# A change to a kernel

A Trainium2 kernel in Tile. Each change is traced through the code before it is run; then its result is given, and at the end why.

## The inputs

From the reference program:

~~~python
kernel_name = 'mk_adj_ffn_d2_adj_256_47e885'
~~~

The reference program's inputs, by name, type and shape:

~~~text
x: float32 [4096, 256]
adj: float32 [4096, 4096]
L0_gnn_gcn_w: float32 [256, 256]
L0_gnn_gcn_b: float32 [256]
L0_gnn_ln_g: float32 [256]
L0_gnn_ln_b: float32 [256]
L0_gnn_w_in: float32 [256, 1024]
L0_gnn_conv_w: float32 [512, 4]
L0_gnn_conv_b: float32 [512]
L0_gnn_w_xp: float32 [512, 48]
L0_gnn_w_dt: float32 [16, 512]
L0_gnn_b_dt: float32 [512]
L0_gnn_A_log: float32 [512, 16]
L0_gnn_D_skip: float32 [512]
L0_gnn_w_out: float32 [512, 256]
L0_ffn_gate_w: float32 [256, 8]
L0_ffn_gate_b: float32 [8]
L0_ffn_W1: float32 [8, 256, 512]
L0_ffn_b1: float32 [8, 512]
L0_ffn_W2: float32 [8, 512, 256]
L0_ffn_b2: float32 [8, 256]
L1_gnn_W_proj: float32 [256, 256]
L1_gnn_b_proj: float32 [256]
L1_gnn_W_gcn: float32 [256, 256]
L1_gnn_b_gcn: float32 [256]
L1_ffn_router_w1: float32 [256, 128]
L1_ffn_router_b1: float32 [128]
L1_ffn_router_w2: float32 [128, 6]
L1_ffn_router_b2: float32 [6]
L1_ffn_expert_w1: float32 [6, 256, 256]
L1_ffn_expert_b1: float32 [6, 256]
L1_ffn_expert_w2: float32 [6, 256, 256]
L1_ffn_expert_b2: float32 [6, 256]
L1_ffn_expert_w3: float32 [6, 256, 256]
L1_ffn_expert_b3: float32 [6, 256]
~~~

## The kernel

This version passes the check below. Parts that the changes do not touch are left out, as marked.

~~~python
from contextlib import ExitStack
import concourse.bass as bass
import concourse.tile as tile
from concourse import mybir
from concourse.bass import ds
from concourse.masks import make_identity, make_upper_triangular
from concourse._compat import with_exitstack
F32 = mybir.dt.float32
BF16 = mybir.dt.bfloat16
I32 = mybir.dt.int32
AF = mybir.ActivationFunctionType
ALU = mybir.AluOpType
AX = mybir.AxisListType
PSUM = bass.MemoryType.PSUM
DRAM = bass.MemoryType.DRAM
P = 128
CW = 512
TPC = CW // P
TR = 256
# ... lines 20 to 25 left out
def kernel_body(ctx: ExitStack, tc: tile.TileContext, out: bass.AP, **a):
    nc = tc.nc
    x, adj, adjT = a["x"], a["adj"], a["adjT"]
    N, D = x.shape
    DB = D // P
    NT = N // P
    NC = N // CW
    DI = a["L0_gnn_w_out"].shape[0]
    MB = DI // P
    NS = a["L0_gnn_A_log"].shape[2]
    R = a["L0_gnn_w_dt"].shape[0]
    KC = a["L0_gnn_conv_w"].shape[2]
    E0 = a["L0_ffn_gate_w"].shape[2]
    HB = a["L0_ffn_b1"].shape[2]
    E1 = a["L1_ffn_router_w2"].shape[1]
    def tokens(ap, c):
        return ap[c * CW:(c + 1) * CW, :].rearrange("(t p) d -> p t d", p=P)
    const = ctx.enter_context(tc.tile_pool(name="const", bufs=1))
# ... lines 44 to 47 left out
    mhalf = const.tile([P, NT // 2], F32, name="mhalf")
    nc.gpsimd.memset(mhalf, -0.5)
    cmax = const.tile([1, NC], F32, name="cmax")
    x1d = [dram.tile([CW, D], F32, name=f"x1d{c}") for c in range(NC)]
    def load(pool, src, name, eng=None):
        t = pool.tile(list(src.shape), F32, name=name)
        (eng or nc.sync).dma_start(t, src)
        return t
    def load_bcast(pool, vec, name):
        t = pool.tile([P, vec.shape[1]], F32, name=name)
        nc.sync.dma_start(t, vec.to_broadcast([P, vec.shape[1]]))
        return t
    def layernorm(src, dst, scalar=False):
        T = src.shape[1]
        st = small.tile([P, T, 6], F32, name="ln_st")
        mv = small.tile([P, T, 2], F32, name="ln_mv")
        rs = small.tile([P, T], F32, name="ln_rs")
        for t in range(T):
# ... lines 66 to 68 left out
        nc.gpsimd.tensor_tensor(rs, rs, mhalf[:, :T], ALU.pow)
        if scalar:
            nm = small.tile([P, T], F32, name="ln_nm")
            nc.vector.scalar_tensor_tensor(nm, mv[:, :, 0], -1.0, rs, ALU.mult, ALU.mult)
        for t in range(T):
# ... lines 74 to 83 left out
    def transpose_chunk(psum, tag, src, evac):
        for k in range(DB):
            ps = psum.tile([P, CW], F32, name="ps_tr", tag=tag)
# ... lines 87 to 89 left out
    def router(ps, bias_b, E, rev, renorm, oh, wv, pool):
        T = ps.shape[1]
        lg = pool.tile([P, T, E], F32, name=f"rt_lg{T}")
        nc.vector.tensor_tensor(lg, ps, bias_b.unsqueeze(1).to_broadcast([P, T, E]), ALU.add)
        sh = [P, T, E]
        red = pool.tile([P, T, 6], F32, name=f"rt_red{T}")
        def col(i):
            return red[:, :, i:i + 1]
# ... lines 98 to 103 stand in the diff
        nc.vector.tensor_tensor(p, lg, col(1).to_broadcast(sh), ALU.mult)
        hots = [oh[:, :, 0, :], oh[:, :, 1, :]]
        q = p
        for i in range(2):
            best = col(2 + i)
            nc.vector.tensor_reduce(best, q, AX.X, ALU.max)
            nc.vector.tensor_tensor(hots[i], q, best.to_broadcast(sh), ALU.is_equal)
            nc.vector.tensor_tensor(hots[i], hots[i], rev, ALU.mult)
            nc.vector.tensor_reduce(col(4), hots[i], AX.X, ALU.max)
            nc.vector.tensor_tensor(hots[i], rev, col(4).to_broadcast(sh), ALU.is_equal)
# ... lines 114 to 119 stand in the diff
            nc.vector.tensor_tensor(col(3), col(3), col(2), ALU.subtract)
            nc.scalar.activation(col(4), col(3), AF.Exp)
            nc.vector.tensor_scalar(col(5), col(4), 1.0, None, ALU.add)
            nc.vector.reciprocal(wv[:, :, 0:1], col(5))
            nc.vector.tensor_tensor(wv[:, :, 1:2], col(4), wv[:, :, 0:1], ALU.mult)
    def layer_T(psum, tag, xT, w, func, bias, dst, kb, mb):
        for m in range(mb):
            ps = psum.tile([P, CW], F32, name="ps_lt", tag=tag)
            for k in range(kb):
                nc.tensor.matmul(
                    ps, w[:, k, m * P:(m + 1) * P], xT[:, k, :], start=(k == 0), stop=(k == kb - 1)
# ... lines 131 to 138 left out
    class Dispatch:
        def __init__(self, pool, E, name, batches, c0=0):
            self.E, self.pool, self.name, self.T, self.c0 = E, pool, name, batches, c0
            self.t0 = [sum(batches[:b]) for b in range(len(batches))]
            self.NT = NT = sum(batches)
            self.K = 2 * NT * P // TR + E - 1
            self.wv = pool.tile([P, NT, 2], F32, name=f"{name}_wv")
            self.hi = pool.tile([P, 2 * NT], F32, name=f"{name}_hi")
            self.lo = None
            self.row = {}
            self.xd = dram.tile([NT * P, D], F32, name=f"{name}_xd")
            self.S = 1 << (NT // TPC - 1).bit_length()
            self.ys = dram.tile([2 * self.S * CW + self.K * TR, D], F32, name=f"{name}_ys")
            self.count = pool.tile([P, 1, E], F32, name=f"{name}_count")
            self.start()
            self.sent = []
            self.oh = []
            for T in sorted(set(batches), reverse=True):
                n = batches.count(T)
                t = pool.tile([P, n, 2 * T + 1, E], BF16, name=f"{name}_oh{T}")
                nc.gpsimd.memset(t[:, :, :1, :], 0.0)
                self.oh += [t[:, b] for b in range(n)]
            self.rev = pool.tile([P, max(batches), E], F32, name=f"{name}_rev")
            nc.vector.tensor_scalar(
                self.rev, iota[:, :E].unsqueeze(1).to_broadcast([P, max(batches), E]),
                -1.0, float(E), ALU.mult, ALU.add,
            )
            self.group = pool.tile([P, NT, 2], BF16, name=f"{name}_group")
            for i in range(2):
                nc.vector.tensor_scalar(
                    self.group[:, :, i], iota[:, :NT], float(i * self.S * TPC), None, ALU.add
                )
        def start(self):
            nc.vector.tensor_scalar(
# ... lines 173 to 185 stand in the diff
            if (2 * G + 1) * E <= CW:
                tot = ps[:, G * E:]
            else:
                tot = psum.tile([P, CW], F32, name="ps_pl1", tag=tag)
            nc.tensor.matmul(
                ps[:, :G * E], tri, oh[:, 1:, :].rearrange("p g e -> p e g"),
                start=True, stop=True,
            )
# ... lines 194 to 199 stand in the diff
                flat, onesf[:, :1].to_broadcast([P, E * (G + 1)]), tot[:, :(G + 1) * E], 0.0,
                ALU.mult, ALU.add,
            )
            from_ = pool.tile([P, E, 1], F32, name="pl_from")
            nc.vector.tensor_tensor(
                from_, self.count.rearrange("p o e -> p e o"), at[:, :, :1], ALU.subtract
            )
            nc.vector.tensor_tensor(at, at, from_.to_broadcast([P, E, G + 1]), ALU.add)
            nc.vector.tensor_copy(self.count, at[:, :, G:].rearrange("p e o -> p o e"))
            one = at[:, :, :G]
# ... lines 210 to 215 stand in the diff
            nc.vector.tensor_tensor(
                one, one, oh[:, 1:, :].rearrange("p g e -> p e g"), ALU.mult
            )
            nc.vector.tensor_reduce(row, one.rearrange("p e g -> p g e"), AX.X, ALU.add)
            nc.vector.tensor_copy(rowi, row)
            nc.vector.tensor_scalar(loi, rowi, P - 1, None, ALU.bitwise_and)
            nc.vector.tensor_scalar(rowi, rowi, P.bit_length() - 1, None, ALU.arith_shift_right)
            nc.vector.tensor_copy(row, loi)
# ... lines 224 to 235 stand in the diff
            self.C = F * TR // P
            self.xd = dp.xd if xd is None else xd
            pool = dp.pool
            self.src = pool.tile([P, self.C], I32, name=f"{name}_src")
            self.dst = pool.tile([P, self.C], I32, name=f"{name}_dst")
# ... lines 241 to 251 stand in the diff
            base = small.tile([P, E], F32, name="tb_base", bufs=1)
            coef = small.tile([P, 1, E], F32, name="tb_coef", bufs=1)
            tmp = tp.tile([P, F, E], F32, name="tb_tmp", bufs=1)
            ge = tp.tile([P, F, E + 1], F32, name="tb_ge", bufs=1)
            ex = tp.tile([P, F], F32, name="tb_ex", bufs=1)
            slot = tp.tile([P, F, 2], F32, name="tb_slot", bufs=1)
# ... lines 258 to 265 left out
            if other is not None:
                nc.vector.tensor_tensor(nt, nt, other.used[:, :E], ALU.subtract)
# ... lines 268 to 283 left out
            if other is not None:
                nc.vector.scalar_tensor_tensor(
                    coef[:, 0, :], other.used[:, :E], 2.0, coef[:, 0, :], ALU.mult, ALU.add
# ... lines 287 to 291 left out
            )
            nc.vector.scalar_tensor_tensor(
                slot[:, :, 0], ge[:, :, E], -float(2 * SPAN), slot[:, :, 0], ALU.mult, ALU.add
# ... lines 295 to 301 stand in the diff
                eq = hots((P, 3, S, C))
                hot = eq[:, 2]
                nc.vector.tensor_tensor(
                    hot, slots, dp.hi[:, g0:g0 + S].unsqueeze(2).to_broadcast([P, S, C]),
                    ALU.is_equal,
                )
                nc.scalar.activation(eq[:, 0], hot, AF.Identity, scale=part1)
                nc.vector.tensor_tensor(
# ... lines 310 to 320 stand in the diff
            t4 = tp.tile([P, C], F32, name="tb_t4", bufs=1)
            no = tp.tile([P, C], F32, name="tb_no", bufs=1)
            tok = tp.tile([P, C], F32, name="tb_tok", bufs=1)
            nc.vector.tensor_copy(inv, ps[:, :2 * C].rearrange("p (a c) -> p a c", a=2))
            nc.vector.tensor_copy(grp, inv[:, 1, :])
            nc.vector.tensor_scalar(grp, grp, dp.S * TPC - 1, None, ALU.bitwise_and)
# ... lines 327 to 332 left out
            yield
            self.bias = []
            for n, b in enumerate(biases):
                bk = dp.pool.tile([P, b.shape[2], F], F32, name=f"{name}_b{n}")
                for m in range(b.shape[2]):
# ... lines 338 to 343 left out
                self.bias.append(bk)
# ... lines 345 to 352 left out
            nc.vector.tensor_scalar(inv[:, 1, :], iota[:, :C], float(P), part1, ALU.mult, ALU.add)
            nc.vector.tensor_scalar(
                inv[:, 1, :], inv[:, 1, :],
                float(2 * dp.S * CW + self.c0 * TR + TPC - 1), None, ALU.add,
# ... lines 357 to 366 left out
            yield
# ... lines 368 to 374 left out
        def put(self, k, yk):
            dp = self.dp
            for j in range(TR // P):
# ... lines 378 to 387 left out
                dp.sent.append(s_)
# ... lines 389 to 394 left out
    class Route:
        def __init__(self, dp, psum, tags, pool, fm, source, hidden, w, bias_b):
            self.dp, self.psum, self.tags, self.pool = dp, psum, tags, pool
            self.source, self.hidden, self.w, self.bias_b = source, hidden, w, bias_b
            self.ps = {}
            self.fm = fm
        def prepare(self, b):
            dp, E = self.dp, self.dp.E
            xn = self.pool.tile([P, TPC, D], F32, name="xn_r")
            c = dp.c0 + b
            layernorm(self.source[:, c * TPC:(c + 1) * TPC, :], xn)
            xT = self.pool.tile([P, DB, CW], F32, name="xnT_r", tag="fm", bufs=self.fm)
# ... lines 407 to 410 left out
            xT = self.hidden(xT)
# ... lines 412 to 417 left out
        def choose(self, b):
            dp, E = self.dp, self.dp.E
            logits = self.ps.pop(b)[:, :TPC * E].rearrange("p (t e) -> p t e", e=E)
            dp.choose(b, logits, self.bias_b, True, small)
            dp.place(b, self.psum, self.tags[2], small)
            dp.one_hot(b)
    def expert_tiles(jobs, psum, pool, weights, bias_out, layers, kb_out, also=None):
        ps_h, ps_o, ps_t = psum
        def finish(dp, k, w, bk, hT):
            ps = ps_o.tile([P, 2, D], F32, name="ps_y")
            for j in range(2):
                for m in range(kb_out):
                    nc.tensor.matmul(
                        ps[:, j, :], hT[:, m, j * P:(j + 1) * P], w[:, m, :],
# ... lines 432 to 436 left out
        def layer(w, xT, mb, func, bias, name):
            hT = pool.tile([P, mb, TR], F32, name=name)
            for mm in range(mb // 2):
                ps = ps_h.tile([P, 2, TR], F32, name="ps_h")
                for j in range(2):
                    m = 2 * mm + j
                    for d in range(DB):
                        nc.tensor.matmul(
                            ps[:, j, :], w[:, d, m * P:(m + 1) * P], xT[:, d, :],
                            start=(d == 0), stop=(d == DB - 1),
                        )
                    nc.scalar.activation(hT[:, m, :], ps[:, j, :], func, bias=bias[:, m])
            return hT
        def tile_of(dp, k, prev):
# ... lines 451 to 454 left out
            for n, (src, shape) in enumerate(weights):
                w = pool.tile(shape, F32, name=f"wk{n}", bufs=3)
                nc.sync.dma_start(w, src(e))
                ws.append(w)
            bk = pool.tile([P, D], F32, name="bk", bufs=3)
            nc.sync.dma_start(bk, bias_out[ds(e, 1), :].to_broadcast([P, D]))
            ps = ps_t.tile([P, DB, TR], F32, name="ps_xt")
            for d in range(DB):
# ... lines 463 to 466 left out
            hT = pool.tile([P, DB, TR], F32, name="xkT")
            nc.vector.tensor_copy(hT, ps)
            for n, (mb, func) in enumerate(layers):
                hT = layer(ws[n], hT, mb, func, dp.bias[n][:, :, k:k + 1], f"hk{n}")
                if n == 0 and prev is not None:
                    finish(*prev)
            return dp, k, ws[-1], bk, hT
# ... lines 474 to 479 left out
    def combine(dp, pool, c, src, dst, parts=1):
        T = TPC // parts
        yg = [pool.tile([P, TPC, D], F32, name="yg", bufs=3) for _ in range(2)]
        for t0 in range(0, TPC, T):
            for i in range(2):
                r0 = (i * dp.S + c) * CW
                rows = dp.ys[r0:r0 + CW, :].rearrange("(p t) d -> p t d", t=TPC)
                ld = nc.sync.dma_start(yg[i][:, t0:t0 + T, :], rows[:, t0:t0 + T, :])
                for o in dp.sent[-4:]:
                    after(ld, o)
        for t0 in range(0, TPC, T):
            for t in range(t0, t0 + T):
# ... lines 492 to 497 left out
            yield
    r0 = ctx.enter_context(tc.tile_pool(name="route0", bufs=1))
    big = ctx.enter_context(tc.tile_pool(name="big", bufs=1))
# ... lines 501 to 506 stand in the diff
        wp = s1.enter_context(tc.tile_pool(name="w_gnn0", bufs=1))
        w1p = s1.enter_context(tc.tile_pool(name="work1", bufs=1))
        w2p = s1.enter_context(tc.tile_pool(name="work2", bufs=2))
        adp = s1.enter_context(tc.tile_pool(name="adj0", bufs=3))
        ps_y = s1.enter_context(tc.tile_pool(name="ps_y", bufs=2, space=PSUM, reuse_waits="tile"))
        ps_pt = s1.enter_context(tc.tile_pool(name="ps_pt", bufs=1, space=PSUM, reuse_waits="tile"))
        ps_a = s1.enter_context(tc.tile_pool(name="ps_a", bufs=1, space=PSUM, reuse_waits="tile"))
        ps_m = s1.enter_context(tc.tile_pool(name="ps_m", bufs=1, space=PSUM, reuse_waits="tile"))
        def adjacency(r0, j4):
            at = adp.tile([P, 4, HW], F32, name="at")
            nc.sync.dma_start(
                at,
                adjT[j4 * 4 * P:(j4 + 1) * 4 * P, r0:r0 + HW].rearrange("(j p) i -> p j i", p=P),
            )
            return at
        HW = CW // 2
        ats = []
        for c in range(NC):
            sl = xl[:, c * TPC:(c + 1) * TPC, :]
            nc.sync.dma_start(sl, tokens(x, c))
            if 0 < c < 4:
                ats.append(adjacency(0, c - 1))
# ... lines 529 to 540 left out
        dp = Dispatch(r0, E0, "d0", [NT // 2, 2 * TPC, 2 * TPC])
        xd0 = dram.tile([N // 2, D], F32, name="d0_xdf")
        part0 = [
            Part(dp, "d0f", FIRST0, full=True, xd=xd0), Part(dp, "d0r", dp.K - FIRST0, FIRST0)
        ]
        sums, nmean, ssq, dev, shift0 = (
            r0.tile([P, NT], F32, name=f"x1_{n}") for n in ("sum", "mean", "ssq", "dev", "shift")
        )
        lgs = r0.tile([P, NT, E0], F32, name="lgs")
        junk = ra.tile([P, D], F32, name="junk")
        H = MB // 2
        GS = NS // 2
        STEPS = H * 2 * GS
# ... lines 554 to 562 left out
        def propagation(c):
            halves = psts[c] = []
            for r0 in range(c * CW, c * CW + CW, HW):
                pt = ps_pt.tile([P, DB, HW], F32, name="pt", tag="pt")
                for j4 in range(NT // 4):
                    at = ats.pop(0) if ats else adjacency(r0, j4)
                    for jj in range(4):
                        j = 4 * j4 + jj
                        for k in range(DB):
                            nc.tensor.matmul(
                                pt[:, k, :], xl[:, j, k * P:(k + 1) * P], at[:, jj, :],
                                start=(j == 0 and k == 0), stop=(j == NT - 1 and k == DB - 1),
                            )
                        yield
                pts = w1p.tile([P, DB, HW], F32, name="pts", bufs=2)
                nc.scalar.copy(pts, pt)
                halves.append(pts)
                yield True
        class Front:
# ... lines 582 to 597 left out
            def __init__(self, c):
                self.c = c
                self.pts = psts.pop(c)
                self.h = w1p.tile([P, TPC, D], F32, name="h", tag="h")
                self.st = small.tile([P, TPC, 6], F32, name="ln_st")
                self.mv = small.tile([P, TPC, 2], F32, name="ln_mv")
                self.rs = small.tile([P, TPC], F32, name="ln_rs")
                self.nm = small.tile([P, TPC], F32, name="ln_nm")
                self.ps, self.psy = {}, {}
            def at(self, i, plan=None):
# ... lines 608 to 610 left out
            def psum(self, key, shape=(P, CW)):
# ... lines 612 to 652 left out
            def do_turned(self, k):
                if k == 0:
                    self.hT = w1p.tile([P, DB, CW], F32, name="hT", tag="hT")
# ... lines 656 to 754 left out
        class Tail:
            def __init__(self, c, hh, kept=None, slow=False):
                self.c, self.hh, self.kept = c, hh, kept
                self.xr = None
                self.todo = [lambda: self.product(0), lambda: self.product(1), self.put]
                if slow:
                    self.todo.insert(2, lambda: None)
            rest = []
            @staticmethod
            def step(tails):
                while Tail.rest:
                    Tail.rest.pop()()
                if tails:
                    tails[0].todo.pop(0)()
                    if len(tails) > 1 and tails[1].xr is None:
                        tails[1].fetch()
                    if not tails[0].todo:
                        tails.pop(0)
# ... lines 773 to 779 left out
                    self.y = adp.tile([P, 4, HW], F32, name="at")
                    nc.sync.dma_start(self.y, self.kept[:, :, self.hh * HW:(self.hh + 1) * HW])
            def product(self, j):
                if self.xr is None:
                    self.fetch()
                if j == 0:
                    self.ps = ps_pt.tile([P, 2, D], F32, name="ps_out", tag="pt")
# ... lines 787 to 792 left out
            def put(self):
# ... lines 794 to 801 left out
                Tail.rest.append(self.squares)
# ... lines 803 to 812 left out
        class Norm:
            def __init__(self, c):
                self.c = c
# ... lines 816 to 828 left out
            def fetch(self):
                self.x = w1p.tile([P, TPC, D], F32, name="xn0", tag=("h", "hT")[self.c % 2])
                nc.sync.dma_start(self.x, tokens(x1d[self.c], 0))
            def normal(self):
# ... lines 833 to 839 left out
                if self.c < NC // 2:
                    nc.sync.dma_start(tokens(xd0, self.c), self.x)
            def turn(self):
                self.ps = []
                for k in range(DB):
                    ps = ps_m.tile([P, CW], F32, name="ps_xnT", tag=f"m{k}")
# ... lines 846 to 849 left out
                    self.ps.append(ps)
            def logits(self):
                xT = w1p.tile([P, DB, CW], F32, name="xnT0", tag="tmp")
                for k in range(DB):
                    nc.scalar.copy(xT[:, k, :], self.ps[k])
                ps = self.ps_l = ps_m.tile([P, TPC, E0], F32, name="ps_lg", tag="m1")
                for t in range(TPC):
                    for k in range(DB):
                        nc.tensor.matmul(
                            ps[:, t, :], xT[:, k, t * P:(t + 1) * P], gate_w[:, k, :],
                            start=(k == 0), stop=(k == DB - 1),
                        )
# ... lines 862 to 869 stand in the diff
            nm = Norm(c)
# ... lines 871 to 877 stand in the diff
                self.ps, self.xr = {}, []
            def fetch(self):
                for hh in range(2):
                    t = w1p.tile([P, 2, D], F32, name="xr", tag="pts", bufs=2)
                    nc.sync.dma_start(t, tokens(x, NC - 1)[:, 2 * hh:2 * hh + 2, :])
                    self.xr.append(t)
            def first(self, hh):
                self.ps[hh] = (ps_pt, ps_a)[hh].tile(
                    [P, 2, D], F32, name=f"ps_out{hh}", tag=("pt", "d2")[hh]
# ... lines 887 to 894 left out
            def add(self, hh, m):
                for j in range(2):
                    o = hh * HW + j * P
                    nc.tensor.matmul(
                        self.ps[hh][:, j, :], self.y[:, m, o:o + P], w_out[:, m, :],
                        start=(m == 0 and j == 0), stop=(m == MB - 1 and j == 1),
                    )
            def norm(self):
# ... lines 903 to 909 stand in the diff
                    for j in range(2):
                        nc.vector.bn_stats(st[:, t0 + j, :], self.ps[hh][:, j, :])
                        nc.vector.bn_aggr(mv[:, t0 + j, :], st[:, t0 + j, :])
# ... lines 913 to 918 left out
                    xn = adp.tile([P, 4, HW], F32, name="at")
                    for j in range(2):
                        nc.scalar.activation(
                            xn[:, j, :], self.ps[hh][:, j, :], AF.Identity,
                            bias=shift0[:, s0 + j:s0 + j + 1], scale=dev[:, s0 + j:s0 + j + 1],
                        )
                    nc.sync.dma_start(tokens(dp.xd, c)[:, t0:t0 + 2, :], xn[:, :2, :])
                    ps_t = (ps_m if hh == 0 else ps_a).tile(
                        [P, DB, HW], F32, name="ps_xnT7", tag=("m0", "d0")[hh]
                    )
                    for k in range(DB):
                        for j in range(2):
# ... lines 931 to 937 stand in the diff
                            nc.tensor.matmul(
                                ps_l[:, t0 + j, :], xT[:, k, j * P:(j + 1) * P], gate_w[:, k, :],
                                start=(k == 0), stop=(k == DB - 1),
                            )
                    done = nc.scalar.copy(lgs[:, s0:s0 + 2, :], ps_l[:, t0:t0 + 2, :])
                for hh in range(2):
# ... lines 944 to 949 stand in the diff
                self.half, r = divmod(i, 2 * GS)
                self.g, self.mi = divmod(r, 2)
                self.m = 2 * self.half + self.mi
                self.f = fronts[c]
                self.paired = c < NC - 1
            def inputs(self, prev):
                if self.mi == 0:
                    self.bb = w2p.tile([P, 2, CW], F32, name="bb")
                    self.cb = w2p.tile([P, 2, CW], F32, name="cb")
# ... lines 959 to 967 left out
            def decay(self, j):
                n = 2 * self.g + j
                last = self.c == NC - 1 and self.i > 20
                tag = banks.pop(0)
                if not last or tag != "d2":
                    banks.append(tag)
                else:
                    tag = banks.pop(0)
                    banks.append(tag)
# ... lines 977 to 998 left out
            def total(self):
                f, m = self.f, self.m
                if self.g == 0:
                    f.psy[m] = ps_y.tile([P, CW], F32, name="psy", tag="psy")
                    nc.tensor.matmul(
                        f.psy[m], dD[:, m, :], f.us[:, m, :], start=True, stop=False
                    )
                last = 0 if self.paired else 1
                for j in range(last + 1):
                    nc.tensor.matmul(
                        f.psy[m], ident, self.hc[:, j, :],
                        start=False, stop=(self.g == GS - 1 and j == last),
                    )
            def gate(self):
                f, m = self.f, self.m
                if self.g == GS - 1:
                    u = f.us[:, m, :]
                    nc.vector.tensor_tensor(u, f.psy.pop(m), f.zs[:, m, :], ALU.mult)
# ... lines 1017 to 1019 left out
        }):
            pe, dve = [PE_STEP] * STEPS, [DVE_STEP] * STEPS
            for i, names in [*Front.PLAN.items(), *Front.EARLY.items()]:
                for name in names:
                    pe[i % STEPS] += PE_COST.get(name.split()[0], 0.0)
                    dve[i % STEPS] += DVE_COST.get(name.split()[0], 0.0)
            pieces = [0] * STEPS
            for i, k in FILLED.items():
                pe[i] += k * PIECE
            for _ in range(2 * NT + 2 - sum(FILLED.values())):
                i = min(range(STEPS), key=lambda i: pe[i] - PE_RATIO * dve[i])
# ... lines 1031 to 1033 left out
            def advance(k=1, wait=False):
                while k > 0:
                    k -= 1
                    if next(prop, None) and wait:
# ... lines 1038 to 1040 left out
            advance(NT + 1)
# ... lines 1042 to 1058 left out
            gate_b = load_bcast(const, a["L0_ffn_gate_b"], "gate_b")
# ... lines 1060 to 1073 left out
            advance(NT + 1)
            fr.do_gcn(1)
            prop, left = propagation(1), 2 * NT + 2 - late
            for i in range(9, STEPS):
                fr.at(i, Front.EARLY)
                fr.at(i)
                k = min(FILL.get(i, 0), left)
# ... lines 1081 to 1086 stand in the diff
                if n == 0:
                    cur = Step(0, 0)
                    cur.inputs(None)
                    das = [cur.decay(0), cur.decay(1)]
                steps.append(cur)
                if i == 5 and c > 0:
                    if c < NC - 1:
                        kept[c - 1] = keep_gated(c - 1)
                    else:
                        tails.extend(Tail(c - 1, hh) for hh in range(2))
                if i == 8 and c == NC - 2:
                    tails.extend(
                        Tail(k, hh, kept[k], k < SLOW) for k in range(c) for hh in range(2)
                    )
                if i == 8:
                    fr = Front(c + 1) if c + 1 < NC else None
                    prop = propagation(c + 2) if c + 2 < NC else iter(())
                if i == STEPS - 1 and fr is not None:
                    fr.at(i, Front.EARLY)
                nxt = Step(*divmod(n + 1, STEPS)) if n + 1 < NC * STEPS else None
# ... lines 1107 to 1111 left out
                for j in range(2):
                    cur.scan(j, old[j])
                    if nxt is not None:
                        das.append(nxt.decay(j))
                if 7 < i < STEPS - 1 and fr is not None:
                    fr.at(i, Front.EARLY)
                if c == NC - 1 and i in NORMS:
# ... lines 1119 to 1123 left out
                while summed < n - 1 and (summed < n - 3 or not steps[summed].paired):
                    steps[summed].total()
                    gated.append(summed)
                    summed += 1
                if i < 8:
# ... lines 1129 to 1135 stand in the diff
                    if i == 22:
                        last = Last()
# ... lines 1138 to 1145 stand in the diff
                if i == 7:
                    while owed:
                        owed = advance(owed, True)
                cur = nxt
            n = NC * STEPS
            while summed < n:
# ... lines 1152 to 1165 stand in the diff
    wp = ctx.enter_context(tc.tile_pool(name="w_ffn0", bufs=1, reuse_waits="tile"))
    early.close()
    with ExitStack() as s2:
        with ExitStack() as st:
            tp = st.enter_context(tc.tile_pool(name="tiles0", bufs=2, reuse_waits="tile"))
            psums = [
                st.enter_context(tc.tile_pool(name=n, bufs=f, space=PSUM, reuse_waits="tile"))
                for n, f in (("ps_h0", 3), ("ps_o0", 2), ("ps_t0", 2))
            ]
            ps_r = st.enter_context(tc.tile_pool(name="ps_r0", bufs=1, space=PSUM, reuse_waits="tile"))
            rp = st.enter_context(tc.tile_pool(name="routing0", bufs=2, reuse_waits="tile"))
# ... lines 1177 to 1184 stand in the diff
                    t0 = dp.t0[b]
                    dp.choose(b, lgs[:, t0:t0 + dp.T[b], :], gate_b, False, rp)
                    yield
                    dp.place(b, ps_r, "pl", rp)
                    yield
                    dp.one_hot(b)
                    yield
                yield from part0[1].tables(inverse(), rp, [b1], 2 * NT, part0[0])
            pieces, loads = others(), []
            def then0(n):
                if n < FIRST0 - 2:
                    for _ in range(3):
                        next(pieces, None)
                elif n == FIRST0 - 2:
                    assert next(pieces, None) is None
                    loads.append(load_bcast(keep, a["L1_gnn_b_gcn_row"], "b_gcn_b"))
                    loads.append(load(wp, a["L1_gnn_W_proj"], "w_proj"))
                    loads.append(load(wp, a["L1_gnn_b_proj"], "b_proj"))
                    loads.append(load(wp, a["L1_gnn_W_gcn"], "w_gcn"))
                elif n < FIRST0 - 1 + NC:
                    c = n - FIRST0 + 1
                    nc.sync.dma_start(x2[:, c * TPC:(c + 1) * TPC, :], tokens(x1d[c], 0))
            def tiles0(jobs, also=None):
                expert_tiles(
                    jobs, psums, tp,
                    [
                        (lambda e: a["L0_ffn_W1"][ds(e, 1)].rearrange("o (k p) h -> p (o k) h", p=P),
                         [P, DB, HB * P]),
# ... lines 1213 to 1218 left out
            tiles0(
                [(part0[0], k) for k in range(FIRST0)] + [(part0[1], k) for k in range(most0)],
# ... lines 1221 to 1224 left out
            nc.vector.tensor_copy(need, part0[1].tiles)
            need = nc.values_load(need[0:1, 0:1], min_val=0, max_val=dp.K)
            with tc.If(need > most0):
                tiles0([(part0[1], k) for k in range(most0, part0[1].F)])
        keep1 = ctx.enter_context(tc.tile_pool(name="keep1", bufs=1, reuse_waits="tile"))
        x3 = keep1.tile([P, NT, D], F32, name="x3")
# ... lines 1231 to 1236 left out
        lo1 = keep1.tile([P, 2 * NT, P], BF16, name="d1_lo")
        dp1 = [
            Dispatch(keep1, E1, "d1a", [TPC] * SPLIT),
            Dispatch(keep1, E1, "d1b", [TPC] * (NC - SPLIT), SPLIT),
        ]
        part1s = [Part(d, d.name + "p", d.K) for d in dp1]
        for d in dp1:
            g0 = 2 * TPC * d.c0
            d.lo = lo1[:, g0:g0 + 2 * d.NT, :]
        def route1(d, pool, psum, tags, fm):
            def hidden(xT):
                rh = pool.tile([P, 1, CW], F32, name="rh", bufs=1)
                layer_T(psum, tags[0], xT, rw1, AF.Relu, rb1, rh, DB, 1)
                return rh
            return Route(d, psum, tags, pool, fm, x3, hidden, rw2, rb2)
        wk = s2.enter_context(tc.tile_pool(name="work_g1", bufs=2, reuse_waits="tile"))
        tb = s2.enter_context(tc.tile_pool(name="tables1", bufs=2, reuse_waits="tile"))
        adp = s2.enter_context(tc.tile_pool(name="adj1", bufs=4, reuse_waits="tile"))
        ps_f = s2.enter_context(tc.tile_pool(name="ps_f", bufs=2, space=PSUM, reuse_waits="tile"))
        ps_m = s2.enter_context(tc.tile_pool(name="ps_m1", bufs=4, space=PSUM, reuse_waits="tile"))
        def node_features(c, parts):
            rows = x2[:, c * TPC:(c + 1) * TPC, :]
            xn = wk.tile([P, TPC, D], F32, name="xn", tag="xn_r")
            T = TPC // parts
            for i, _ in enumerate(combine(dp, wk, c, rows, rows, parts)):
                layernorm(rows[:, i * T:(i + 1) * T, :], xn[:, i * T:(i + 1) * T, :])
            xT = wk.tile([P, DB, CW], F32, name="xnT2", tag="fm", bufs=4)
# ... lines 1264 to 1277 left out
        def propagate1(c, before):
            pf = ps_f.tile([P, TPC, D], F32, name="pf")
            cnt = tb.tile([P, 2, CW], BF16, name="cnt", bufs=1)
            for j2 in range(NT // 2):
                before(j2)
                at = adp.tile([P, 2, CW], F32, name="at1")
# ... lines 1284 to 1323 left out
        def route_of(c):
            d = early[c >= SPLIT]
            table = None
            if c == NC - 2:
                table = part1s[0].tables(
                    ps_f.tile([P, TPC, D], F32, name="pf").rearrange("p t d -> p (t d)")[:, :CW],
                    tb, [eb1, eb2], 2 * dp1[0].NT, None,
                    lambda shape: wk.tile(list(shape), BF16, name="tb_eq", tag="yg", bufs=3),
                )
            def step(j2):
                if j2 == 2:
                    d.prepare(c - d.dp.c0)
                elif j2 == 6:
                    d.choose(c - d.dp.c0)
                elif table is not None:
                    next(table, None)
# ... lines 1340 to 1342 left out
    def tiles1(jobs, psum, pool, also=None):
# ... lines 1344 to 1353 left out
    def to_out(d, b, pool, parts=1):
        c, T = d.c0 + b, TPC // parts
        o = pool.tile([P, TPC, D], F32, name="oc")
        sent = []
        for i, _ in enumerate(combine(d, pool, b, x3[:, c * TPC:(c + 1) * TPC, :], o, parts)):
# ... lines 1359 to 1362 left out
    with ExitStack() as s4:
        tp = s4.enter_context(tc.tile_pool(name="tiles1", bufs=2, reuse_waits="tile"))
        psums = [
            s4.enter_context(tc.tile_pool(name=n, bufs=f, space=PSUM, reuse_waits="tile"))
# ... lines 1367 to 1370 left out
        rp = sr.enter_context(tc.tile_pool(name="route1", bufs=2, reuse_waits="tile"))
# ... lines 1372 to 1378 left out
                ps_r.tile([P, CW], F32, name="ps_inv", tag="m"), rp, [eb1, eb2], 2 * dp1[1].NT
# ... lines 1380 to 1382 left out
        def also(n):
            if n == few[0]:
                assert next(pieces, None) is None
                sr.close()
                op.append(s4.enter_context(tc.tile_pool(name="out1", bufs=2, reuse_waits="tile")))
# ... lines 1388 to 1404 left out
    with tc.If(again > 0):
        with ExitStack() as s3:
            gp = s3.enter_context(tc.tile_pool(name="topk", bufs=1))
            ps_t = s3.enter_context(tc.tile_pool(name="ps_t", bufs=2, space=PSUM))
            ps_m = s3.enter_context(tc.tile_pool(name="ps_m2", bufs=1, space=PSUM))
            with tc.For_i(0, NT, 1) as i:
# ... lines 1411 to 1417 left out
                eq = gp.tile([P, N], BF16, name="eq")
# ... lines 1419 to 1462 left out
        with ExitStack() as s3:
            kp = s3.enter_context(tc.tile_pool(name="again", bufs=1))
            d = Dispatch(kp, E1, "d2", [TPC] * NC)
            pt = Part(d, "d2p", d.K)
            d.lo = lo1
            with ExitStack() as sr:
                ps_r = sr.enter_context(tc.tile_pool(name="ps_r2", bufs=2, space=PSUM))
                rp = sr.enter_context(tc.tile_pool(name="route2", bufs=1))
# ... lines 1471 to 1474 left out
                ps = ps_r.tile([P, CW], F32, name="ps_inv", tag="m")
                for _ in pt.tables(ps, rp, [eb1, eb2], 2 * NT):
                    pass
            psums = [
                s3.enter_context(tc.tile_pool(name=n, bufs=f, space=PSUM))
                for n, f in (("ps_h2", 3), ("ps_o2", 2), ("ps_t2", 2))
            ]
            with tc.tile_pool(name="tiles2", bufs=2) as tp:
# ... lines 1483 to 1543 left out
~~~

## The check

Each version is built for the chip and then run in the instruction-level simulator with its race detector on. The run must end, and the outputs must be finite and agree with the reference within bounds. A version can fail by a data race, a semaphore race, a deadlock, NaN or inf, wrong values, a read of memory that it has not written, or a refusal by the build. The simulator fills memory that was never written with NaN and refuses most reads of bytes that still belong to an earlier tile. Tile gives a tile its slot at its first write; tiles of one tag take their slots in the order in which the code first writes them, while other ready work may be reordered; a deadlock over slots is found when the kernel is built.

## Change 1, to the kernel above

~~~diff
--- before.py
+++ after.py
@@ -98,6 +98,7 @@
         nc.vector.tensor_reduce(col(0), lg, AX.X, ALU.max)
         nc.vector.tensor_tensor(lg, lg, col(0).to_broadcast(sh), ALU.subtract)
         nc.scalar.activation(lg, lg, AF.Exp)
+        yield
         nc.vector.tensor_reduce(col(1), lg, AX.X, ALU.add)
         nc.vector.reciprocal(col(1), col(1))
         p = pool.tile(sh, F32, name=f"rt_p{T}")
@@ -114,6 +115,7 @@
             if i == 0:
                 nc.vector.scalar_tensor_tensor(lg, hots[0], -4.0, p, ALU.mult, ALU.add)
                 q = lg
+                yield
         if not renorm:
             nc.vector.tensor_copy(wv, red[:, :, 2:4])
         else:
@@ -173,13 +175,19 @@
                 self.count[:, 0, :], iota[:, :self.E], float(SPAN), None, ALU.mult
             )
         def choose(self, b, logits, bias_b, renorm, pool):
+            for _ in self.choosing(b, logits, bias_b, renorm, pool):
+                pass
+        def choosing(self, b, logits, bias_b, renorm, pool):
             T, t0 = self.T[b], self.t0[b]
             hots = self.oh[b][:, 1:, :].rearrange("p (t i) e -> p t i e", i=2)
-            router(
+            yield from router(
                 logits, bias_b, self.E, self.rev[:, :T, :], renorm, hots,
                 self.wv[:, t0:t0 + T, :], pool,
             )
         def place(self, b, psum, tag, pool):
+            for _ in self.placing(b, psum, tag, pool):
+                pass
+        def placing(self, b, psum, tag, pool):
             E, G, g0 = self.E, 2 * self.T[b], 2 * self.t0[b]
             oh = self.oh[b]
             ps = tot = psum.tile([P, CW], F32, name="ps_pl0", tag=tag)
@@ -194,6 +202,7 @@
             nc.tensor.matmul(
                 tot[:, :(G + 1) * E], ones, oh.rearrange("p g e -> p e g"), start=True, stop=True
             )
+            yield
             flat = pool.tile([P, E * (G + 1)], F32, name=f"pl_at{G}")
             at = flat.rearrange("p (e g) -> p e g", e=E)
             nc.vector.tensor_tensor_scan(
@@ -210,6 +219,7 @@
             nc.vector.tensor_tensor(
                 one, one, ps[:, :G * E].rearrange("p (e g) -> p e g", e=E), ALU.add
             )
+            yield
             row = pool.tile([P, G], F32, name=f"pl_row{G}")
             rowi = pool.tile([P, G], I32, name=f"pl_rowi{G}")
             loi = pool.tile([P, G], I32, name=f"pl_loi{G}")
@@ -224,12 +234,38 @@
             nc.vector.tensor_copy(self.hi[:, g0:g0 + G], rowi)
             self.row[b] = row
         def one_hot(self, b):
+            for _ in self.one_hots(b):
+                pass
+        def one_hots(self, b):
             g0, G, S, row = 2 * self.t0[b], 2 * self.T[b], 2 * TPC, self.row.pop(b)
             for g in range(0, G, S):
                 nc.vector.tensor_tensor(
                     self.lo[:, g0 + g:g0 + g + S, :], iota.unsqueeze(1).to_broadcast([P, S, P]),
                     row[:, g:g + S].unsqueeze(2).to_broadcast([P, S, P]), ALU.is_equal,
                 )
+                yield
+    class Carve:
+        def __init__(self, room):
+            self.room, self.at, self.tags = room, 0, {}
+        def tile(self, shape, dtype, name, bufs=1):
+            if name not in self.tags:
+                size = shape[1] * (shape[2] if len(shape) > 2 else 1)
+                size *= shape[3] if len(shape) > 3 else 1
+                words = (size * (2 if dtype == BF16 else 4) + 31) // 32 * 8
+                self.tags[name] = [self.at, words, size, 0]
+                self.at += words * bufs
+                assert self.at <= self.room.shape[1]
+            at, words, size, n = tag = self.tags[name]
+            tag[3] = (n + 1) % bufs
+            t = self.room[:, at + words * n:at + words * (n + 1)]
+            if dtype != F32:
+                t = t.bitcast(dtype)
+            t = t[:, :size]
+            if len(shape) == 3:
+                t = t.rearrange("p (a b) -> p a b", b=shape[2])
+            elif len(shape) == 4:
+                t = t.rearrange("p (a b c) -> p a b c", b=shape[2], c=shape[3])
+            return t
     class Part:
         def __init__(self, dp, name, F, c0=0, full=False, xd=None):
             self.dp, self.name, self.F, self.c0, self.full = dp, name, F, c0, full
@@ -241,11 +277,12 @@
             self.exps = pool.tile([P, F], I32, name=f"{name}_exps")
             self.tiles = pool.tile([1, 1], F32, name=f"{name}_tiles")
             self.used = pool.tile([P, E0], F32, name=f"{name}_used") if full else None
-        def tables(self, ps, tp, biases, NG, other=None, hots=None):
+        def tables(self, ps, tp, biases, NG, other=None, hots=None, held=False):
             dp, E, F, C, name = self.dp, self.dp.E, self.F, self.C, self.name
             if hots is None:
                 def hots(shape):
-                    return tp.tile(list(shape), BF16, name="tb_eq", bufs=3)
+                    return tp.tile(list(shape), BF16, name="tb_eq", bufs=NG // S if held else 3)
+            S, eqs = 2 * TPC, {}
             nt = small.tile([P, E], F32, name="tb_nt", bufs=1)
             nti = small.tile([P, E], I32, name="tb_nti", bufs=1)
             ct = small.tile([P, 1, E], F32, name="tb_ct", bufs=1)
@@ -295,7 +332,12 @@
             )
             nc.vector.tensor_scalar(slot[:, :, 1], slot[:, :, 0], 1.0, None, ALU.add)
             yield
-            S = 2 * TPC
+            def products(ps, g0):
+                for g in range(S):
+                    nc.tensor.matmul(
+                        ps[:, :2 * C], dp.lo[:, g0 + g, :], eqs[g0][:, :2, g, :],
+                        start=(g0 + g == 0), stop=(g0 + g == NG - 1),
+                    )
             group = dp.group.rearrange("p t i -> p (t i)")
             slots = slot.rearrange("p f h -> p (f h)").unsqueeze(1).to_broadcast([P, S, C])
             for g0 in range(0, NG, S):
@@ -310,11 +352,14 @@
                     eq[:, 1], hot, group[:, g0:g0 + S].unsqueeze(2).to_broadcast([P, S, C]),
                     ALU.mult,
                 )
-                for g in range(S):
-                    nc.tensor.matmul(
-                        ps[:, :2 * C], dp.lo[:, g0 + g, :], eq[:, :2, g, :],
-                        start=(g0 + g == 0), stop=(g0 + g == NG - 1),
-                    )
+                eqs[g0] = eq
+                if not held:
+                    products(ps, g0)
+                yield
+            if held:
+                ps = ps()
+                for g0 in range(0, NG, S):
+                    products(ps, g0)
                 yield
             inv = tp.tile([P, 2, C], F32, name="tb_inv", bufs=1)
             grp = tp.tile([P, C], I32, name="tb_grp", bufs=1)
@@ -501,6 +546,7 @@
     gn = big.tile([P, NT, D], F32, name="gn")
     xl = gn
     onehots = gn[:, :NT // 2, :].bitcast(BF16).rearrange("p a (b c) -> p (a b) c", c=P)
+    room = Carve(gn[:, NT // 2:, :].rearrange("p a b -> p (a b)"))
     early = ExitStack()
     ra = early.enter_context(tc.tile_pool(name="route0a", bufs=1, side="right"))
     with ExitStack() as s1:
@@ -862,8 +908,10 @@
             def keep(self):
                 nc.scalar.copy(lgs[:, self.c * TPC:(self.c + 1) * TPC, :], self.ps_l)
         SLOW = 3
+        TAILS = {(NC - 2, i): 2 for i in range(24, STEPS)}
+        TAILS.update({(NC - 1, i): 0 for i in range(4)})
         NORMS, NPIECES = {}, {}
-        for i, c0, c1 in ((1, 0, 3), (13, 3, 5), (19, 5, 6), (25, 6, 7)):
+        for i, c0, c1 in ((1, 0, 4), (13, 4, 5), (19, 5, 6), (25, 6, 7)):
             NORMS[i] = lambda s0=c0 * TPC, n=(c1 - c0) * TPC: Norm.root(s0, n)
             NORMS[i + 1] = lambda s0=c0 * TPC, n=(c1 - c0) * TPC: Norm.shift(s0, n)
         for c in range(NC - 1):
@@ -871,7 +919,8 @@
             for d, piece in (
                 (-2, nm.fetch), (0, nm.normal), (1, nm.turn), (2, nm.logits), (3, nm.keep)
             ):
-                NPIECES.setdefault(10 + 3 * c + d, []).append(piece)
+                i = (10 + 2 * c if c < NC // 2 else 10 + 3 * c) + d
+                NPIECES.setdefault(i, []).append(piece)
         class Last:
             def __init__(self):
                 self.y = fronts[NC - 1].us
@@ -903,7 +952,7 @@
                 c = NC - 1
                 mv = small.tile([P, TPC, 2], F32, name="ln_mv")
                 st = small.tile([P, TPC, 6], F32, name="ln_st")
-                xn, xT = [], []
+                xTs = w1p.tile([P, 2, DB, HW], F32, name="xnT7", tag="h")
                 ps_l = ps_m.tile([P, TPC, E0], F32, name="ps_lg", tag="m1")
                 for hh in range(2):
                     t0, s0 = 2 * hh, c * TPC + 2 * hh
@@ -931,7 +980,7 @@
                             nc.tensor.transpose(
                                 ps_t[:, k, j * P:(j + 1) * P], xn[:, j, k * P:(k + 1) * P], ident
                             )
-                    xT = w1p.tile([P, DB, HW], F32, name="xnT7", tag=("h", "hT")[hh])
+                    xT = xTs[:, hh]
                     nc.scalar.copy(xT, ps_t)
                     for j in range(2):
                         for k in range(DB):
@@ -944,6 +993,21 @@
                     after(nc.scalar.copy(self.xr[hh], self.ps[hh]), done)
                     rows = tokens(x1d[c], 0)[:, 2 * hh:2 * hh + 2, :]
                     nc.sync.dma_start(rows, self.xr[hh])
+        def first_half(biases):
+            yield from dp.choosing(0, lgs[:, :dp.T[0], :], gate_b, False, ra)
+            yield
+            yield from dp.placing(0, ps_pt, "pt", ra)
+            yield
+            table = part0[0].tables(
+                lambda: ps_m.tile([P, CW], F32, name="ps_inv", tag="m0"),
+                room, biases, NT, held=True,
+            )
+            next(table)
+            yield
+            for _ in dp.one_hots(0):
+                next(table)
+                yield
+            yield from table
         class Step:
             def __init__(self, c, i):
                 self.c, self.i = c, i
@@ -1081,6 +1145,9 @@
                 advance(k)
                 left -= k
             advance(left)
+            dp.lo = onehots
+            b1s = []
+            firsts = first_half(b1s)
             steps, tails, kept, gated, summed, owed = [], [], {}, [], 0, 0
             for n in range(NC * STEPS):
                 c, i = divmod(n, STEPS)
@@ -1129,7 +1196,8 @@
                     fronts[c].at(STEPS + i)
                 elif fr is not None:
                     fr.at(i)
-                Tail.step(tails)
+                for _ in range(TAILS.get((c, i), 1)):
+                    Tail.step(tails)
                 if c == NC - 1:
                     for piece in NPIECES.get(i, ()):
                         piece()
@@ -1138,8 +1206,10 @@
                         last.first(1)
                     elif i == 24:
                         last.fetch()
-                    elif i == 25:
+                    elif i == 26:
                         last.first(0)
+                    if i >= 20:
+                        next(firsts)
                     elif i in (27, 28):
                         last.residual(i - 27)
                 owed = advance(pieces[i] + owed, True)
@@ -1152,14 +1222,12 @@
                 steps[summed].total()
                 gated.append(summed)
                 summed += 1
+            next(firsts)
             for k in gated:
                 steps[k].gate()
             for m in range(H, MB):
                 for hh in range(2):
                     last.add(hh, m)
-        dp.lo = onehots
-        dp.choose(0, lgs[:, :dp.T[0], :], gate_b, False, ra)
-        dp.place(0, ps_y, "psy", ra)
         last.norm()
     keep = ctx.enter_context(tc.tile_pool(name="keep", bufs=1, reuse_waits="tile"))
     x2 = keep.tile([P, NT, D], F32, name="x2")
@@ -1177,8 +1245,8 @@
             def inverse():
                 return ps_r.tile([P, CW], F32, name="ps_inv", tag="pl")
             b1 = load(wp, a["L0_ffn_b1"], "b1")
-            dp.one_hot(0)
-            for _ in part0[0].tables(inverse(), rp, [b1], NT):
+            b1s.append(b1)
+            for _ in firsts:
                 pass
             def others():
                 for b in (1, 2):
~~~

### Trace

**Step 1. Hunks in order.**
- `router` gains two yields and becomes a generator.
- `choose`, `place` and `one_hot` become wrappers that drain `choosing`, `placing` and `one_hots`. `placing` yields after its matmuls and again after `one` is finished.
- `Carve` hands out slices of `room`, the second half of `gn`.
- `tables` gains `held`: it keeps one `eq` per group in `eqs`, and runs all products at the end into `ps()`.
- `room` is defined beside `onehots`.
- `TAILS` sets the number of Tail steps, `NORMS[1]` covers chunks 0 to 3, and the Norm pieces for low c move earlier.
- `Last.norm` uses one `xTs` tile with tag `h` in place of tags `h` and `hT`.
- `first_half` chains choosing, placing (`ps_pt`, tag `pt`), one_hots and tables (`ps_m`, tag `m0`).
- `dp.lo = onehots` and `firsts` move before the step loop.
- In the last chunk, `last.first(0)` moves from 25 to 26, and `if i >= 20: next(firsts)` is put between that branch and `elif i in (27, 28)`.
- One more `next(firsts)` follows the totals; the rest is drained after `b1` is loaded.

**Step 2. Sizes.** The batches `[NT // 2, 2 * TPC, 2 * TPC]` with TPC = 4 must cover NT, so NT = 32, and NC = 8. Batch 0 has T = 16 and G = 32. `one_hots(0)` runs g = 0, 8, 16, 24, four trips. `tables` with NG = 32 and S = 8 also has four groups, so `held` asks for NG // S = 4 `eq` buffers, one per live group.

**Step 3. Are the generators driven correctly?** `choosing` uses `yield from router`. Both synchronous callers, `dp.choose(b, ...)` and `Route.choose`, reach the draining wrapper, so their code still executes. In `one_hots` the row is popped at the first next, which comes after `placing` sets `self.row[b] = row`. The calls match.

**Step 4. How far does `firsts` advance?** With STEPS = 32 the calls at i = 20 to 31 number 12, and one more follows. This value is consistent with indices 27, 28 and `range(24, STEPS)`. Router stops at 1 and 2; the yield after it is 3; placing gives 4 and 5; the yield after placing is 6. The table's first yield, then the yield after it, is 7. The four one_hot trips are 8 to 11. Call 12 takes `ps_inv` and issues the products. Call 13 copies `ps` into `inv` and reaches the yield before `self.bias`. No StopIteration arises from the printed yields, and `biases` is read only after `b1s.append(b1)`.

**Step 5. Does held read one_hots before they are written?** Trip k writes `lo` group k, then `next(table)` makes `eq` group k. The products run after trip four, so all 32 `lo` slices and all four `eq` tiles are written first. In `Carve.tile`, `tag[3]` is incremented on each call, and a new `eq` gets `at + words * n` with n = 0, 1, 2, 3. Each group has its own bytes.

**Step 6. Is `gn` free by then?** `xl = gn` is read by `propagation`. The last propagation, for chunk 7, is created at c = 5, i = 8, and any debt is paid by i = 7 of the next chunk through `while owed`. `firsts` starts writing `lo` and `room` in chunk 7 at call 7, i = 26. The reads are issued earlier, and Tile's access tracking on `gn` orders the writes after them.

**Step 7. The `pt` slot.** `ps_pt` has one buffer. Placing writes `ps_pl0` at i = 23 and finishes reading it at i = 24; `last.first(0)` takes `pt` at 26. That order suits one slot. A question is whether `tot = psum.tile(... tag=tag)` ever runs here: with G = 32 the test is 65·E ≤ 512, true up to E0 = 7. With E0 = 8 it would be 520; `ps_pl1` would then need the only slot while `ps_pl0` is still to be read by the later add, and that add depends on the scan of `tot`. That would be a cycle found at build. E0 is not worked out here from the input shapes, so this stays possible and is not established.

**Step 8. The other PSUM and tag moves.** `ps_inv` takes `m0` on call 12, and call 13 reads it before `last.norm` asks for `m0`. `xTs` is [P, 2, DB, 256] = [P, DB, 512] in words, the size of `hT`; with D = 256 from the kernel name it is 1024 words, equal to `h`. Both halves are written by `nc.scalar.copy(xT, ps_t)` before the logits matmuls read them.

**Step 9. NORMS and Norm pieces.** Norm pieces for c = 0..3 begin at 8 + 2c, after the root at 1 and shift at 2. c = 3 fetches at 14 and normalises at 16. For c = 4 the normalise is at 22, after the root at 13. `TAILS` takes two steps per i from 24 in chunk 6 and none at i 0 to 3 of chunk 7. The Tail list's full timing depends on left-out lines.

**Step 10. The branch chain in the last chunk.** After the change the text is:
`elif i == 26: last.first(0)`
`if i >= 20: next(firsts)`
`elif i in (27, 28): last.residual(i - 27)`
The new `if` ends the former chain, and the residual branch becomes its `elif`. At i = 26, `first(0)` runs, then `next`. At i = 27 the condition `i >= 20` is true, so `next(firsts)` runs and the `elif` is not tested. i = 28 goes the same way. For i < 20 the `elif` is tested and is false. Thus `last.residual` is never called, for either half.

**Step 11. What is lost?** `last.fetch()` loads rows of `x` for chunk 7 into `self.xr`. `add` accumulates only `self.y` times `w_out`. `norm` takes statistics of `self.ps[hh]`, then overwrites `xr` by `nc.scalar.copy(self.xr[hh], self.ps[hh])` and stores it in `x1d[7]`. In the printed lines nothing else brings `xr` into PSUM. The body of `residual` is left out, but its name and the fetched `x` leave the residual add as its task. `add` starts the group at m = 0 and stops it at the last m, so the group is well formed without it. Values stay finite, but chunk 7 lacks its input term for 512 tokens, and its norm, routing and output follow.

**Step 12. Weighing.** The missing residual occurs on every schedule. A slot cycle in `pt` would come earlier, at build, but only if E0 is 8 or more. The forecast is a finished run whose values disagree with the reference, with a build-time deadlock as the main alternative.

Verdict before the run: it gives wrong values (chance of passing: 3 in 100).

### Result

The version deadlocked.

~~~text
DeadlockException: Deadlock detected!
Tile ps_pl1_7201 (needed by I-7203, InstMatmult from kernel.py::202) is waiting for a slot of tag 'pt' of pool 'ps_pt' (bufs=1); all of that tag's slots are held by ps_pl0_7200.
Tile da_7247 (needed by I-7248, InstActivation from kernel.py::1042) is waiting for a slot of tag 'd1' of pool 'ps_a' (bufs=1); all of that tag's slots are held by da_7207.
Tile cb_7329 (needed by I-7331, InstDMACopy from kernel.py::1024) is waiting for a slot of tag 'cb' (without tag= or offset=, a tile's tag is its name) of pool 'work2' (bufs=2); all of that tag's slots are held by cb_7172, cb_7241.
Tile bb_7384 (needed by I-7386, InstDMACopy from kernel.py::1024) is waiting for a slot of tag 'bb' (without tag= or offset=, a tile's tag is its name) of pool 'work2' (bufs=2); all of that tag's slots are held by bb_7240, bb_7328.
If the tiles on a line above must be live at the same time, raise bufs= for their tag or give some of them another tag.
  line 1608, in kernel: with tile.TileContext(nc) as tc:
~~~

## Trying a fix

Step 7 left this open: `ps_pl1_7201` shows 65·E0 > 512, and `ps_pl0_7200` keeps the only `pt` slot for the later add. The `da`, `cb` and `bb` lines likely follow. Step 10's lost residual also needs mending. One bank must serve totals, then prefixes.

~~~diff
--- before.py
+++ after.py
@@ -192,12 +192,4 @@
             oh = self.oh[b]
             ps = tot = psum.tile([P, CW], F32, name="ps_pl0", tag=tag)
-            if (2 * G + 1) * E <= CW:
-                tot = ps[:, G * E:]
-            else:
-                tot = psum.tile([P, CW], F32, name="ps_pl1", tag=tag)
-            nc.tensor.matmul(
-                ps[:, :G * E], tri, oh[:, 1:, :].rearrange("p g e -> p e g"),
-                start=True, stop=True,
-            )
             nc.tensor.matmul(
                 tot[:, :(G + 1) * E], ones, oh.rearrange("p g e -> p e g"), start=True, stop=True
@@ -217,4 +209,8 @@
             nc.vector.tensor_copy(self.count, at[:, :, G:].rearrange("p e o -> p o e"))
             one = at[:, :, :G]
+            nc.tensor.matmul(
+                ps[:, :G * E], tri, oh[:, 1:, :].rearrange("p g e -> p e g"),
+                start=True, stop=True,
+            )
             nc.vector.tensor_tensor(
                 one, one, ps[:, :G * E].rearrange("p (e g) -> p e g", e=E), ALU.add
@@ -1209,8 +1205,8 @@
                     elif i == 26:
                         last.first(0)
+                    elif i in (27, 28):
+                        last.residual(i - 27)
                     if i >= 20:
                         next(firsts)
-                    elif i in (27, 28):
-                        last.residual(i - 27)
                 owed = advance(pieces[i] + owed, True)
                 if i == 7:
~~~

The totals fill (G + 1)·E words of one tile, the scan reads them, and only then does the `tri` matmul overwrite that tile for the add. No second slot is requested, and `first(0)` asks for `pt` after the add. The residual branch rejoins its chain. The new wait of the matmul on the scan follows code order. Left-out lines of `Last`, and later slots hidden by the first deadlock, remain the risk. Chance of passing: 80 in 100.

The patched version passed the check.

The run confirms that one `pt` slot suffices once the totals and the prefixes use one tile in turn; the patched version was not run on a chip. The patch cures the fault. It gives up issuing the `tri` matmul before the scan, at every `place` call, also where one bank held both. Copying the prefixes to SBUF before the totals would be another remedy; it was not run. The residual hunk was not tested alone.

## Why change 1 failed

The rule comes from the check and the printed pools: a tile takes its slot at its first write, so two tiles of one tag that are live together need two slots. `ps_pt` has `bufs=1`.

Before the change, the call `dp.place(0, ps_y, "psy", ra)` protected these lines, because `ps_y` has `bufs=2`. The `else` branch of the helper could then take its second tile while the first was still unread.

On a chip. The build stops while the instructions are being ordered, so no program exists and nothing reaches a chip.

The trace in hindsight. Step 7 traced the very cycle, then left it as "possible and is not established". Step 12 ranked the lost residual above it, although a slot cycle stops the build first.

Printed code pointed further. In the passing kernel batch 0 is placed in `ps_y`, with two slots, while batches 1 and 2 go to `ps_r` with `bufs=1`. For those, G = 16 and 33·E ≤ 512 holds up to E = 15. The single slot of `ps_r` in a passing kernel therefore bounds E0 at 15, and two slots matter for this dispatch only at batch 0, from E = 8. The two slots of `ps_y` are only a hint of E0 from 8 on, because the accumulators `f.psy[m]` of two values of m use that pool as well.

Step 6 errs slightly: call 7 is i = 26, but `lo` is first written on call 8, i = 27. Step 1 errs in saying that `placing` yields again "after `one` is finished": that yield follows the add of `ps` into `one`, and the multiplication of `one` by `oh` comes after it.

Step 10 reads the `elif` correctly. The patched version lacks that fault, since it restores `elif i in (27, 28)` to the chain. The loss that Step 11 infers rests on the left-out body of `residual` and was not run by itself.

To carry over. When a call is moved to another tile pool, count the tiles of one tag that its helper keeps live in each branch against the new pool's `bufs`. Treat the old pool's larger count as a reason to check whether the costlier branch is taken; it may be there for the pool's other tiles.
